# Softmax sums inverted through a DRAM round trip, with double-buffered `rec_wide`, for all batches but the last

A Trainium2 kernel in raw Bass, reviewed for correctness before it was run.

## The reference

~~~python
import numpy as np
import jax
import jax.numpy as jnp
def _softmax(x, axis=-1):
    return jax.nn.softmax(x, axis=axis)
def _gelu(x):
    return jax.nn.gelu(x, approximate=True)
def _silu(x):
    return jax.nn.silu(x)
def _sigmoid(x):
    return jax.nn.sigmoid(x)
def _layernorm(x, axis=-1, eps=1e-05):
    m = jnp.mean(x, axis=axis, keepdims=True)
    v = jnp.var(x, axis=axis, keepdims=True)
    return (x - m) / jnp.sqrt(v + eps)
def _scatter_add(tgt, idx, src, axis=0):
    return tgt.at[idx].add(src)
def _segment_sum(src, seg, n):
    return jax.ops.segment_sum(src, seg, n)
kernel_name = 'mk_prb_d1_jaxref_r4_d2ff12'
def setup_inputs(seed: int=0):
    np.random.seed(seed)
    _w = jnp.asarray
    def _L0_attn_setup():
        import jax, jax.numpy as jnp
        import numpy as np
        B, S, E, H = (2, 512, 256, 16)
        D = E // H
        NEG_INF = -1e+30
        def alibi_slopes(n_head):
            return jnp.asarray([2.0 ** (-8.0 * (i + 1) / n_head) for i in range(n_head)], dtype=jnp.float32)
        key = jax.random.key(seed)
        ks = jax.random.split(key, 5)
        scale = 0.02
        return {'x': jax.random.normal(ks[0], (B, S, E), dtype=jnp.float32), 'W_kqv': jax.random.normal(ks[1], (E, 3 * E), dtype=jnp.float32) * scale, 'b_kqv': jnp.zeros((3 * E,), dtype=jnp.float32), 'W_proj': jax.random.normal(ks[2], (E, E), dtype=jnp.float32) * scale, 'b_proj': jnp.zeros((E,), dtype=jnp.float32), 'slopes': alibi_slopes(H)}
    _L0_attn_in = _L0_attn_setup()
    def _L0_ffn_setup():
        import jax, jax.numpy as jnp
        import numpy as np
        key = jax.random.key(seed)
        k0, k1, k2, k3 = jax.random.split(key, 4)
        B, S, D, F, E = (8, 512, 256, 512, 8)
        x = jax.random.normal(k0, (B, S, D), dtype=jnp.float32)
        Wg = jax.random.normal(k1, (D, E), dtype=jnp.float32) * 0.02
        W1 = jax.random.normal(k2, (E, D, F), dtype=jnp.float32) * 0.02
        W2 = jax.random.normal(k3, (E, F, D), dtype=jnp.float32) * 0.02
        return {'x': x, 'Wg': Wg, 'W1': W1, 'W2': W2}
    _L0_ffn_in = _L0_ffn_setup()
    _d = {'L0_attn_x': _L0_attn_in['x'], 'L0_attn_W_kqv': _L0_attn_in['W_kqv'], 'L0_attn_b_kqv': _L0_attn_in['b_kqv'], 'L0_attn_W_proj': _L0_attn_in['W_proj'], 'L0_attn_b_proj': _L0_attn_in['b_proj'], 'L0_attn_slopes': _L0_attn_in['slopes'], 'L0_ffn_Wg': _L0_ffn_in['Wg'], 'L0_ffn_W1': _L0_ffn_in['W1'], 'L0_ffn_W2': _L0_ffn_in['W2']}
    _x0 = _d['L0_attn_x']
    _d['L0_attn_x'] = jax.random.normal(jax.random.fold_in(jax.random.key(seed), 1), (8, 512, 256), dtype=_x0.dtype)
    del _x0
    return _d
def reference(L0_attn_x, L0_attn_W_kqv, L0_attn_b_kqv, L0_attn_W_proj, L0_attn_b_proj, L0_attn_slopes, L0_ffn_Wg, L0_ffn_W1, L0_ffn_W2):
    def _L0_attn_ref(x, W_kqv, b_kqv, W_proj, b_proj, slopes):
        import jax, jax.numpy as jnp
        import numpy as np
        B, S, E, H = (2, 512, 256, 16)
        D = E // H
        NEG_INF = -1e+30
        def alibi_slopes(n_head):
            return jnp.asarray([2.0 ** (-8.0 * (i + 1) / n_head) for i in range(n_head)], dtype=jnp.float32)
        b, s, e = x.shape
        kqv = x @ W_kqv + b_kqv
        k, q, v = jnp.split(kqv, 3, axis=-1)
        k = k.reshape(b, s, H, D)
        q = q.reshape(b, s, H, D)
        v = v.reshape(b, s, H, D)
        attn = jnp.einsum('bqhd,bkhd->bhqk', q, k) * (1.0 / jnp.sqrt(jnp.float32(D)))
        i = jnp.arange(s)[:, None]
        j = jnp.arange(s)[None, :]
        rel = (j - i).astype(jnp.float32)
        bias = slopes[:, None, None] * jnp.tril(rel)
        bias = jnp.where(j > i, NEG_INF, bias)
        attn = jax.nn.softmax(attn + bias[None], axis=-1)
        y = jnp.einsum('bhqk,bkhd->bqhd', attn, v).reshape(b, s, e)
        return y @ W_proj + b_proj
    def _L0_ffn_ref(x, Wg, W1, W2):
        import jax, jax.numpy as jnp
        import numpy as np
        B, S, D = x.shape
        E = Wg.shape[1]
        T = B * S
        cap = max(1, T // E)
        xt = x.reshape(T, D)
        logits = xt @ Wg
        probs = jax.nn.softmax(logits, axis=-1)
        pT = probs.T
        _, top_idx = jax.lax.top_k(pT, cap)
        sel = jnp.zeros((E, T), dtype=bool).at[jnp.arange(E)[:, None], top_idx].set(True)
        masked = jnp.where(sel, pT, -jnp.inf)
        assigned = sel.any(axis=0)
        tok2exp = jnp.where(assigned, jnp.argmax(masked, axis=0), jnp.argmax(pT, axis=0))
        weights = jnp.take_along_axis(probs, tok2exp[:, None], axis=1)[:, 0]
        out = jnp.zeros_like(xt)
        for e in range(E):
            gate = jnp.where(tok2exp == e, weights, 0.0)
            h = jax.nn.gelu(xt @ W1[e], approximate=False) @ W2[e]
            out = out + gate[:, None] * h
        return out.reshape(B, S, D)
    x = L0_attn_x
    xn = _layernorm(x, axis=-1)
    x = x + _L0_attn_ref(xn, L0_attn_W_kqv, L0_attn_b_kqv, L0_attn_W_proj, L0_attn_b_proj, L0_attn_slopes) + _L0_ffn_ref(xn, L0_ffn_Wg, L0_ffn_W1, L0_ffn_W2)
    return x
_drawn_inputs = setup_inputs
def setup_inputs(seed=0):
    import zlib
    import numpy as np
    out = dict(_drawn_inputs(seed))
    spreads = {'L0_attn_b_kqv': (0.0, 0.278), 'L0_attn_b_proj': (0.0, 0.1)}
    factors = {'L0_ffn_Wg': 4.0, 'L0_ffn_W1': 3.803, 'L0_ffn_W2': 3.721, 'L0_attn_slopes': 2.909}
    for name, (base, spread) in spreads.items():
        noise = np.random.default_rng([zlib.crc32(name.encode()), seed]).standard_normal(out[name].shape)
        drawn = base * np.exp(spread * noise) if base else spread * noise
        out[name] = jnp.asarray(drawn.astype(out[name].dtype))
    for name, factor in factors.items():
        out[name] = (out[name] * factor).astype(out[name].dtype)
    return out
~~~

## The kernel before

This version passed the check below.

Parts that the change does not touch are left out, as marked.

~~~python
from contextlib import ExitStack
import concourse.bass as bass
from concourse import mybir
F32, F16, BF16 = mybir.dt.float32, mybir.dt.float16, mybir.dt.bfloat16
I32, U32 = mybir.dt.int32, mybir.dt.uint32
ALU = mybir.AluOpType
ACT = mybir.ActivationFunctionType
AX = mybir.AxisListType.X
P = 128
B, S, E, H, D = 8, 512, 256, 16, 16
T = B * S
NT = T // P
TB = S // P
EC = E // P
X, FF = 8, 512
FC = FF // P
CAP = T // X
SLOTS = 8
AHEAD = 6
TILES = NT + X
HG = 4
NG = H // HG
NP = H // 2
WS = 256.0
WQ = 16.0
SCORE = 1.0 / (4.0 * WQ * WQ)
POS = 32.0
SHIFT = 32768.0
NEG = -1e30 / SCORE
FAR_Q = -60000.0
EPS = 1e-5
HALF = 64
R_DATA = 3
BLOCKS = 3
ROWS = BLOCKS * D
R_SHIFT = R_DATA + ROWS
R_FREE = R_SHIFT + 2
QROWS = ROWS + 2
FARS = HALF - R_FREE
FAR = -(-S // (2 * FARS + 1))
MID = 256
VW = D + 1
ROW = 2 * E + 4
BITS = 30
ROUTED = 4
SCATTERS = ((5, 4), (6, 4))
YN = NG + 1
NO_TOKEN = 1 << 20
UNITS = [((0, 3),), ((1, 3),), ((0, 2), (0, 0)), ((1, 2), (1, 0)), ((0, 1), (1, 1))]
NU = len(UNITS)
PIECES = [(0, (0,)), (1, (0,)), (0, (1, 3)), (1, (1, 3)), (None, (2,))]
PARTS = [(c, j) for c in range(2) for j in range(len(PIECES))]
NSJ = len(PARTS)
SLOTS_ROW = NSJ * NG
LEAD = 10
STEPS = [(0, u) for u in (1, 8, 15, 22, 29, 36)] + [(n, u) for n in range(1, ROUTED) for u in (2, 8, 14)]
at_slot = lambda n, u: (n + u // SLOTS_ROW, u % SLOTS_ROW // NSJ, u % NSJ)
COUNT_AT = {at_slot(n, u): it for it, (n, u) in enumerate(STEPS)}
TOTAL_AT = {at_slot(n, u + 5): it for it, (n, u) in enumerate(STEPS)}
TAKE_AT = {at_slot(n, u + 6): it for it, (n, u) in enumerate(STEPS)}
assert 2 * len(STEPS) == BITS
UNITS_BY = lambda n, u: min((n * SLOTS_ROW + u + LEAD) // 2, NU * NG * (B - 1))
UNITS_AT = lambda n, u: range(UNITS_BY(n, u) if n + u else 0, UNITS_BY(n, u + 1))
TURN = SLOTS_ROW - LEAD + 1
PROJECT = {(2, 2): (0, (0, 1)), (2, 3): (0, (2, 3)), (2, 5): (1, (0, 1)), (2, 6): (1, (2, 3)),
           (2, 8): (2, (0, 1)), (2, 9): (2, (2, 3)), (3, 3): (3, (0, 1)), (3, 4): (3, (2, 3))}
RESIDUAL = {(2, 4): 0, (2, 7): 1, (3, 0): 2, (3, 5): 3}
W_AT = (0, 512, 1024, 896)
W_ALL = 1280
PIECES_AT = {3: (0,), 6: (1, 2, 3)}
NQ = 4
def layer(nc, x, w_kqv, b_kqv, w_proj, b_proj, slopes, wg, w1, w2, out):
    x_t = x.rearrange("b (t p) e -> b p t e", p=P)
    qk_d = [nc.dram_tensor(f"{n}_parts", [B, 2, r, NP * S], F16, kind="Internal").ap() for n, r in (("k", ROWS), ("q", QROWS))]
    xa_d = nc.dram_tensor("x_plus_attention", [T, E], F32, kind="Internal").ap()
    ws_d = nc.dram_tensor("expert_parts", [X, P, 2, 2, 1024], F16, kind="Internal").ap()
    xs_d = nc.dram_tensor("sorted_rows", [TILES * P, ROW // 2], I32, kind="Internal").ap()
    out_rows = out.rearrange("b s e -> (b s) e")
    xa_t = xa_d.rearrange("(b t p) e -> b p t e", p=P, t=TB)
    with ExitStack() as ctx:
        def sb(name, shape, dt):
            return ctx.enter_context(nc.sbuf_tensor(name, shape, dt))
        def sem(name):
            return ctx.enter_context(nc.semaphore(name))
        def sems(name, n=2):
            return [sem(f"{name}{i}") for i in range(n)]
        ps = ctx.enter_context(nc.psum_tensor("ps", [P, 8, 512], F32))
        bank = [ps[:, i, :] for i in range(8)]
# ... lines 89 to 100 left out
        sno = sb("sno", [P, TILES, X], F32)
        iot = sb("iot", [P, TILES * X], I32)
        tok = sb("tok", [P, NT], I32)
        w_h = sb("w_h", [P, EC, 3 * E + X], F16)
        w_l = sb("w_l", [P, EC, 3 * E + X], F16)
        bqk = sb("bqk", [P, 4], F32)
        wp = sb("wp", [P, NG, E], F32)
        sl = sb("sl", [P, 7, H], F32)
        slb = sb("slb", [P, 3, H], F16)
        qs = sb("qs", [P, 2, 2, NP, S], F16)
        ks = sb("ks", [P, 2, NP, S], F16)
        pr_all = sb("pr_all", [P, 8, W_ALL], F32)
        vt = sb("vt", [P, B, TB, H, VW], F32)
        xnp = sb("xnp", [P, NT, ROW], F16)
        ysb = sb("ysb", [P, 2, S], F32)
        yt = sb("yt", [P, S // 32, 32], F32)
        rec = sb("rec", [P, S // 32], F32)
        rec_wide = sb("rec_wide", [P, S], F32)
        yn = sb("yn", [P, YN, S], F32)
        xr = sb("xr", [P, TB, E], F32)
        mx = sb("mx", [P, 2, 2, NP, TB], F32)
        cc = sb("cc", [HALF, 2, P], F16)
        w_low = sb("w_low", [P, 2, 512], F16)
        lg = sb("lg", [P, NT, X], F32)
        pe8 = sb("pe8", [P, NT, X], F32)
        pr = sb("pr", [P, X, NT], F32)
        thr8 = sb("thr8", [P, X], F32)
        thr = sb("thr", [P, 1], F32)
        cand = sb("cand", [P, 3], F32)
        cnt1 = sb("cnt1", [P, 3], BF16)
# ... lines 131 to 134 left out
        r8 = sb("r8", [P, 6, X], F32)
        rr = [sb(f"rr{i}", [P, X, NT], F32) for i in range(3)]
        gtb = sb("gtb", [P, X, NT], BF16)
        prt = rr[0][:, :, :].rearrange("p e t -> p (e t)")
        third = rr[1][:, :, :].bitcast(BF16)[:, :, 0:NT]
        prt_e = prt.rearrange("p (e t) -> p e t", e=X)
        pos = sb("pos", [P, NT], I32)
        ecmp = sb("ecmp", [P, TILES, X], F32)
        eidf = sb("eidf", [P, TILES], F32)
        place = sb("place", [P, SLOTS], F32)
        codes = sb("codes", [P, TILES // SLOTS], I32)
        bvs = w_low[:, :, :].rearrange("p a b -> p (a b)").bitcast(F32)[:, 0:NG * 32].rearrange("p (g c) -> p g c", g=NG)
        posi = rec_wide[:, :].bitcast(I32)
        c_rows = ysb[:, 0, :].bitcast(F16)[:, 0:S]
        K_POS, K_ONES = slice(0, 3), slice(32, 34)
        K_FAR, Q_FAR = slice(64, 64 + 2 * FARS), slice(96, 96 + 2 * FARS)
        wk_f = yn[:, :, :].rearrange("p a b -> p (a b)")[:, 0:EC * (3 * E + X)].rearrange("p (k c) -> p k c", k=EC)
        flat = pr_all[:, :, :].rearrange("p a b -> p (a b)")
        at = [0]
        def cut(n_bytes, dt, pattern=None, **dims):
            n = n_bytes // 4
            v = flat[:, at[0]:at[0] + n]
            at[0] += n
            assert at[0] <= 8 * W_ALL
            v = v if dt == F32 else v.bitcast(dt)
            return v.rearrange(pattern, **dims) if pattern else v
        xin = [cut(4096, F32, "p (t e) -> p t e", t=TB) for _ in range(3)]
        xn = cut(4096, F32, "p (t e) -> p t e", t=TB)
# ... lines 163 to 191 left out
        w_split = sem("w_split")
        x_in, x_free = sems("x_in", 3), sem("x_free")
        stats = sem("stats")
        std_made = sem("std_made")
        xn_made, xw_made = sem("xn_made"), sem("xw_made")
        t_made, t_used = sem("t_made"), sem("t_used")
        qk_made, hi_made, lo_made = sem("qk_made"), sem("hi_made"), sem("lo_made")
        parts_out = [sems(f"parts_out{p}_", 4) for p in range(2)]
        v_made, v_used = sem("v_made"), sem("v_used")
        we_in, we_hi, we_lo, we_out = sems("we_in"), sem("we_hi"), sem("we_lo"), sems("we_out")
        sl_made, al_made, rows_in = sem("sl_made"), sem("al_made"), sems("rows_in", 3)
        lg_made, exp8, pr_made = sem("lg_made"), sem("exp8"), sem("pr_made")
        grp_in = [sems(f"grp_in{p}_", NG) for p in range(2)]
        xr_in, xa_out = sem("xr_in"), sem("xa_out")
        sm_made, max_made = sem("sm_made"), sem("max_made")
        ct_made, c_made, c_in = sem("ct_made"), sem("c_made"), sems("c_in")
        s_made, exp_made, sel_made = sem("s_made"), sem("exp_made"), sem("sel_made")
        y_zero, y_made, y_copied, y_normal = sem("y_zero"), sem("y_made"), sem("y_copied"), sem("y_normal")
        pj_made, xadd_made = sem("pj_made"), sem("xadd_made")
        cnt_made, tot_made = sem("cnt_made"), sem("tot_made")
        rt_dve, rt_pe = sem("rt_dve"), sem("rt_pe")
        pos_made, scattered, list_init, w1_in, w2_in = sem("pos_made"), sem("scattered"), sem("list_init"), sem("w1_in"), sem("w2_in")
        xs_in, tt_made, xT_made, h_made, hg_made, hh_made, hl_made, o_made, ob_made = (
            sems("xs_in", SLOTS), sem("tt_made"), sem("xT_made"), sem("h_made"), sem("hg_made"), sem("hh_made"),
            sem("hl_made"), sem("o_made"), sem("ob_made"))
        xg_in, ob_out = sems("xg_in", SLOTS), sems("ob_out", SLOTS)
        rec_made = sem("rec_made")
        consts = sem("consts")
        apart = sem("apart")
        zrows_in, bvs_zero, bias_made, wp_made = sem("zrows_in"), sem("bvs_zero"), sem("bias_made"), sem("wp_made")
        zeros, marks_read, tot_read = sem("zeros"), sem("marks_read"), sem("tot_read")
        prt_made, thr_made = sem("prt_made"), sem("thr_made")
        block = ctx.enter_context(nc.Block())
        def after(eng, signal, value):
            if not isinstance(value, int) or value > 0:
                eng.wait_ge(signal, value)
        def wait_apart(eng, signal, value):
            eng.wait_ge(signal, value)
            eng.sem_inc(apart, 1)
        def halves(st, rows):
            return [st[HALF * e + rows.start:HALF * e + rows.stop] for e in range(2)]
        @block.sync
        def _(sp):
# ... lines 235 to 241 left out
            sp.wait_ge(const_made, 11)
            for j in range(HG):
                sp.dma_start(wp[32 * j:32 * j + D, :, :],
                             w_proj.rearrange("(g j d) n -> j d g n", g=NG, d=D)[j]).then_inc(cst_in, 16)
            sp.wait_ge(bvs_zero, 1)
            for j in range(HG):
                sp.dma_start(bvs[32 * j:32 * j + D, :, D], b_kqv[2 * E:3 * E].rearrange("(g j d) -> j d g", j=HG, d=D)[j],
                             allow_slow_non_contiguous=True).then_inc(cst_in, 16)
            sp.dma_start(wp[D:D + 1, 0, :], b_proj[None, :]).then_inc(cst_in, 16)
            def zero_rows():
                for p in range(2):
                    for e in range(2):
                        sp.dma_start(qs[HALF * e:HALF * (e + 1), p, 1 - e],
                                     empty[HALF * e:HALF * (e + 1), 0:S][:, None, :].broadcast_to([HALF, NP, S])
                                     ).then_inc(zeros, 16)
                sp.dma_start(qk_d[1][:, :, ROWS:QROWS, :].rearrange("b a r m -> (b a) (r m)"),
                             empty[0:2 * B, 0:S][:, None, :].broadcast_to([2 * B, 2 * NP, S])).then_inc(zrows_in, 16)
            def constant_rows():
                sp.wait_ge(consts, 1)
                sp.wait_ge(zeros, 64)
                def constants(dst, src):
                    n = dst.shape[0]
                    sp.dma_start(dst, c_rows[src][:, None, :].broadcast_to([n, dst.shape[1], S])).then_inc(rows_in[0], 16)
                for e in range(2):
                    r0 = HALF * e
# ... lines 267 to 295 left out
            for n in range(B):
# ... lines 297 to 304 left out
                if 3 <= n <= 6:
                    r = (n - 3) // 2
                    sp.wait_ge(zrows_in, 16)
                    for c in range(4):
                        sp.wait_ge(parts_out[r][c], 32)
                    for g in (0, 1) if n % 2 else (2, 3):
                        load_group(r, g)
            for p in range(2):
# ... lines 313 to 315 left out
            def load_quarter(q):
                x_, a_, j = q // NQ, q % NQ // 2, q % 2
                after(sp, we_lo, q - 1)
                if a_ == 0:
                    sp.dma_start(wq[j], w1[x_, j * P:(j + 1) * P, :]).then_inc(we_in[j], 16)
                else:
                    sp.dma_start(wq[j].rearrange("p (k f) -> p k f", k=2),
                                 w2[x_, 2 * j * P:2 * (j + 1) * P, :]
                                 .rearrange("(k p) f -> p k f", p=P)).then_inc(we_in[j], 16)
            def store_quarter(q):
                x_, a_, j = q // NQ, q % NQ // 2, q % 2
                sp.wait_ge(we_lo, q + 1)
                for part in range(2):
                    sp.dma_start(ws_d[x_, :, part, a_, j * 512:(j + 1) * 512], wq_part[j][part]).then_inc(we_out[j], 16)
            def shift_rows(n):
                sp.wait_ge(c_made, n + 1)
                for e in range(2):
                    for r in range(2):
                        row = HALF * e + R_SHIFT + r
                        sp.dma_start(qs[row:row + 1, n % 2, e].rearrange("p c (t q) -> p (c t) q", q=P),
                                     cc[NP * TB * e:NP * TB * (e + 1), r, :]).then_inc(c_in[n % 2], 16)
            def store_sum(n):
                sp.wait_ge(xadd_made, TB * (n + 1))
                sp.dma_start(xa_t[n], xr[:, :, :]).then_inc(xa_out, 16)
            sp.wait_ge(v_made, NT)
            for q in range(2):
                load_quarter(q)
            for q in range(NQ):
                store_quarter(q)
                load_quarter(q + 2)
            shift_rows(0)
            for n in range(B):
                for g in range(NG):
                    q = NQ * (n + 1) + g
                    if NQ < q <= NQ * X:
                        store_quarter(q - 1)
                    if NQ * X > q + 1 and q > NQ:
                        load_quarter(q + 1)
                    if n == B - 1 and g == 0:
                        sp.wait_ge(scattered, 16 * NT)
                        for j in range(2):
                            sp.wait_ge(we_out[j], 32 * X * 2)
                        for a_ in range(2):
                            sp.dma_start(w1_sb[:, :, a_, :], ws_d[:, :, a_, 0, :].rearrange("x p w -> p x w")).then_inc(w1_in, 16)
                        sp.wait_ge(s_made, NSJ * NG * (B - 1))
                        sp.dma_start(w2_h, ws_d[:, :, 0, 1, :].rearrange("x p w -> p x w")).then_inc(w2_in, 16)
                        sp.dma_start(w2_l, ws_d[:, :, 1, 1, :].rearrange("x p w -> p x w")).then_inc(w2_in, 16)
                    if g == 3 and n < B - 1:
                        shift_rows(n + 1)
                    if g == 3 and n > 0:
                        store_sum(n - 1)
                        sp.wait_ge(xa_out, 16 * n)
                        load_x(n)
                    if n < B - 2:
                        sp.wait_ge(s_made, NSJ * (NG * n + g + 1))
                        load_group(n + 2, g)
            def load_tile(s, k, q):
                sp.dma_start(xs_sb[:, q, :].bitcast(I32), xs_d[bass.ds(s * P, P), :]).then_inc(xs_in[q], 16)
            sp.wait_ge(y_made, NG * B - 1)
            for q in range(SLOTS):
                load_tile(q, 0, q)
# ... lines 377 to 384 left out
        def _(pool):
# ... lines 386 to 455 left out
            step[0] += SLOTS
            mark(pool.memset(empty[:, 2 * E:2 * E + 2].bitcast(I32), NO_TOKEN))
            pool.sem_inc(consts, 1)
            halves_of_rows(4)
            pool.wait_ge(sl_made, 1)
            for e in range(2):
                mark(pool.tensor_copy(qs[0:3, e, 0], sl[0:3, 6, :].rearrange("p (c e) -> p e c", e=2)[:, e][:, :, None]
                                      .broadcast_to([3, NP, S])))
            pool.sem_inc(al_made, 2)
            for n in range(5, B):
                halves_of_rows(n)
            def expert_low(q):
                j = q % 2
                pool.wait_ge(we_hi, q + 1)
                pool.tensor_tensor(wq_part[j][1], wq[j], wq_part[j][0], ALU.subtract).then_inc(we_lo, 1)
            def normalise(G):
                pool.wait_ge(rec_made, G + 1)
                if G >= YN:
                    pool.wait_ge(pj_made, TB * ((G - YN) // NG + 1))
                pool.tensor_tensor(yn[:, G % YN, :], ysb[:, G % 2, :], rec_wide[:, :], ALU.mult).then_inc(y_normal, 1)
            def scatter(t):
                pool.indirect_dma_start(out=xs_d, out_offset=bass.IndirectOffsetOnAxis(ap=pos[:, t:t + 1].bitcast(U32), axis=0),
                                        in_=xnp[:, t, :].bitcast(I32), in_offset=None).then_inc(scattered, 16)
            pool.wait_ge(bias_made, 1)
            for q in range(NQ):
                expert_low(q)
            pool.dma_start(xs_d.rearrange("(s p) c -> p s c", p=P),
                           empty[:, :].bitcast(I32)[:, None, :].broadcast_to([P, TILES, ROW // 2])).then_inc(list_init, 16)
            sent = 0
            for n in range(B):
                if n == ROUTED + 1:
                    pool.wait_ge(pos_made, 1)
                    pool.wait_ge(list_init, 16)
                for g in range(NG):
                    G = NG * n + g
                    for c in range(2):
                        pool.wait_ge(exp_made, NSJ * G + (c + 1) * len(PIECES))
                        h0 = HG * (g % 2) + 2 * c
                        for h in (h0, h0 + 1):
                            c0 = h * W_ALL if h < 7 else h * W_ALL + P - S
                            v = flat[:, c0:c0 + 3 * S].rearrange("p (t q) -> p t q", q=S)
                            v = v[:, :, 0:P] if h < 7 else v[:, :, S - P:S]
                            pool.affine_select(out=v, in_=v, compare_op=ALU.is_ge, fill=0.0, base=0,
                                               pattern=[[0, 3], [1, P]], channel_multiplier=-1).then_inc(sel_made, 1)
                        v = pr_all[:, h0:h0 + 2, W_AT[3]:W_AT[3] + P]
                        pool.affine_select(out=v, in_=v, compare_op=ALU.is_ge, fill=0.0, base=0,
                                           pattern=[[0, 2], [1, P]], channel_multiplier=-1).then_inc(sel_made, 1)
                        if c == 0 and n < X - 1:
                            expert_low(NQ * (n + 1) + g)
                    if G >= 2:
                        normalise(G - 2)
                    for row, each in SCATTERS:
                        for _ in range(each if row == n else 0):
                            scatter(sent)
                            sent += 1
# ... lines 511 to 513 left out
            def tile_c(s, k, q):
                token = xs_sb[:, q, 2 * E:2 * E + 2].bitcast(U32)
                wait_apart(pool, xs_in[q], 16 * (k + 1))
                pool.indirect_dma_start(out=xg[:, q, :], out_offset=None, in_=xa_d,
                                        in_offset=bass.IndirectOffsetOnAxis(ap=token, axis=0),
                                        bounds_check=T - 1, oob_is_err=False).then_inc(xg_in[q], 16)
# ... lines 520 to 541 left out
        def _(act):
# ... lines 543 to 567 left out
            for n in range(B):
                def hi(c):
                    act.wait_ge(qk_made, 4 * n + c + 1)
                    after(act, parts_out[n % 2][c], 32 * (n // 2))
                    act.activation(pt[n % 2][c][:, 0, :], bank[2 + c], ACT.Identity, bias=bqk[:, c:c + 1]).then_inc(hi_made, 1)
                if n < B - 3:
                    act.wait_ge(x_free, n + 1)
                    act.dma_start(xin[n % 3], x_t[n + 3]).then_inc(x_in[n % 3], 16)
                for c in range(4):
                    hi(c)
                    if n < B - 1 and c == 2:
                        take_rows(n + 1)
                if n < B - 2:
# ... lines 581 to 586 left out
            act.wait_ge(lg_made, 1)
            act.activation(pe8[:, :, :], lg[:, :, :], ACT.Exp).then_inc(exp8, 1)
            def expert_high(q):
                j = q % 2
                act.wait_ge(we_in[j], 16 * (q // 2 + 1))
                after(act, we_out[j], 32 * (q // 2))
                act.activation(wq_part[j][0], wq[j], ACT.Copy, scale=WS)
                act.activation(wq[j], wq[j], ACT.Copy, scale=WS).then_inc(we_hi, 1)
            def copy_y(G):
                act.wait_ge(y_made, G + 1)
                after(act, y_normal, G - 1)
                act.activation(ysb[:, G % 2, :], bank[6], ACT.Copy).then_inc(y_copied, 1)
            for q in range(NQ):
                expert_high(q)
            for n in range(B):
                for g in range(NG):
                    G = NG * n + g
                    after(act, y_made, G - 1)
                    for k, (c, j) in enumerate(PARTS):
                        v = NSJ * G + k
                        h0, (e, ts) = HG * (g % 2) + 2 * c, PIECES[j]
                        src, c0 = bank[4 + v % 2], W_AT[ts[0]]
                        if e is None:
                            src, dst = src.rearrange("p (e n) -> p e n", e=2), pr_all[:, h0:h0 + 2, c0:c0 + S // 2]
                        else:
                            dst = pr_all[:, h0 + e, c0:c0 + S]
                        act.wait_ge(s_made, v + 1)
                        act.activation(dst, src, ACT.Exp, scale=SCORE).then_inc(exp_made, 1)
                        if k == 8 and G >= 1:
                            copy_y(G - 1)
                        if k == 5 and n < X - 1:
                            expert_high(NQ * (n + 1) + g)
            copy_y(NG * B - 1)
            def gelu(s, q):
                act.wait_ge(h_made, s + 1)
                after(act, hl_made, s - 1)
                act.activation(hg[:, q, :], bank[2 + q], ACT.Gelu, scale=1.0 / WS).then_inc(hg_made, 1)
                act.wait_ge(hg_made, s + 1)
                after(act, o_made, s - 1)
                act.activation(hh[:, q, 0, :], hg[:, q, :], ACT.Copy).then_inc(hh_made, 1)
            gelu(0, 0)
            gelu(1, 1)
            with act.Fori(1, TILES // 2) as k:
# ... lines 630 to 632 left out
        def _(dve):
# ... lines 634 to 638 left out
            def measure(n):
# ... lines 640 to 642 left out
                mark(last)
                after(dve, std_made, n)
                for t in range(TB):
                    last = dve.bn_aggr(mv[:, t, :], bst[:, t, :])
                last.then_inc(stats, 1)
            def normal_rows(n):
                dve.wait_ge(std_made, n + 1)
                mark(dve.reciprocal(rstd[:, :], std[:, :]))
                after(dve, xw_made, n)
                for t in range(TB):
                    last = dve.tensor_scalar(xn[:, t, :], xin[n % 3][:, t, :], mv[:, t, 0:1], rstd[:, t:t + 1],
                                             ALU.subtract, ALU.mult)
                last.then_inc(xn_made, 1)
                dve.wait_ge(xn_made, n + 1)
# ... lines 657 to 696 left out
            dve.wait_ge(consts, 2)
            bc = lambda ap: ap[:, :, None].broadcast_to([P, NT, X])
            mark(dve.tensor_reduce(r32[:, 0, :], lg[:, :, :], AX, ALU.max))
            mark(dve.tensor_tensor(lg[:, :, :], lg[:, :, :], bc(r32[:, 0, :]), ALU.subtract))
# ... lines 701 to 704 left out
            def row_max(n1, g, k):
# ... lines 706 to 708 left out
                if k == NU - 1:
                    last = dve.tensor_reduce(mx[:, n1 % 2, :, 2 * g:2 * g + 2, 1],
                                             ps[:, 2 * (u % 2):2 * (u % 2) + 2, :].rearrange("p e (c n) -> p e c n", c=2),
                                             AX, ALU.max)
                for c, t in UNITS[k][:0 if k == NU - 1 else None]:
                    w = P * (t + 1)
                    last = dve.tensor_reduce(mx[:, n1 % 2, :, 2 * g + c, t], ps[:, 2 * (u % 2):2 * (u % 2) + 2, c0:c0 + w],
# ... lines 716 to 718 left out
            def make_shift(n1):
                dve.wait_ge(ct_made, n1 + 1)
                if n1 >= 1:
                    dve.wait_ge(c_in[(n1 - 1) % 2], 64 * ((n1 - 1) // 2 + 1))
                v = bank[7][0:HALF, 256:256 + P]
                mark(dve.tensor_scalar(cc[:, 0, :], v, -1.0 / SHIFT, None, ALU.mult))
                dve.scalar_tensor_tensor(out=cc[:, 1, :], in0=v, scalar=-1.0 / SHIFT, in1=cc[:, 0, :],
                                         op0=ALU.mult, op1=ALU.subtract).then_inc(c_made, 1)
            def invert(G):
                dve.wait_ge(y_copied, G + 1)
                mark(dve.transpose(yt[:, :, :].rearrange("p b c -> p (b c)"), ysb[:, G % 2, :]))
                mark(dve.reciprocal(rec[:, :], yt[:, :, D]))
                after(dve, y_normal, G)
                dve.transpose(rec_wide[:, :], rec[:, :, None].broadcast_to([P, S // 32, 32])
                              ).then_inc(rec_made, 1)
            def residual(n, t, src):
                dve.wait_ge(xr_in, 16 * (n + 1))
                dve.wait_ge(pj_made, TB * n + t + 1)
                dve.tensor_tensor(xr[:, t, :], src, xr[:, t, :], ALU.add).then_inc(xadd_made, 1)
            for g in range(NG):
                for k in range(NU):
                    row_max(0, g, k)
            make_shift(0)
            dve.wait_ge(exp8, 1)
            mark(dve.tensor_reduce(r32[:, 1, :], pe8[:, :, :], AX, ALU.add))
            mark(dve.reciprocal(r32[:, 2, :], r32[:, 1, :]))
            mark(dve.tensor_tensor(pr[:, :, :].rearrange("p e t -> p t e"), pe8[:, :, :], bc(r32[:, 2, :]), ALU.mult))
            dve.sem_inc(pr_made, 1)
            def turn_back():
                dve.wait_ge(prt_made, 1)
                mark(dve.tensor_copy(prt, bank[7][:, 0:256]))
            def bisect_count(it):
                mark(dve.tensor_tensor(cand[:, :].bitcast(U32), thr[:, :].bitcast(U32).broadcast_to([P, 3]), bits[:, it, :],
                                       ALU.bitwise_or))
                with nc.allow_low_precision("counts up to 256 are exact"):
                    for j, marks in enumerate((hit, gtb, third)):
                        last = dve.tensor_scalar(marks[:, :, :], prt_e, cand[:, j:j + 1], None,
                                                 ALU.is_ge, ALU.add, accum_out=cnt1[:, j:j + 1])
                last.then_inc(cnt_made, 1)
            def bisect_take(it):
                dve.wait_ge(tot_made, it + 1)
                mark(dve.tensor_scalar(acc[:, :], bank[7][:, 384:387], float(CAP), None, ALU.is_ge))
                dve.sem_inc(tot_read, 1)
                for j in range(3):
                    mark(dve.copy_predicated(thr[:, :], acc[:, j:j + 1], cand[:, j:j + 1]))
                if it == BITS // 2 - 1:
                    dve.sem_inc(thr_made, 1)
            e8 = lambda ap: ap[:, :, None].broadcast_to([P, X, NT])
            t32 = lambda ap: ap[:, None, :].broadcast_to([P, X, NT])
            by_t = lambda ap: ap[:, :, :].rearrange("p e t -> p t e")
            TT = lambda *a, **k: mark(dve.tensor_tensor(*a, **k))
            def offsets(dst, k):
                dve.wait_ge(rt_pe, k)
                mark(dve.tensor_copy(rr[2][:, :, :], bank[7][:, 256:512].rearrange("p (e t) -> p e t", e=X)))
                fl = lambda a_: a_[:, :, :].rearrange("p e t -> p (e t)")
                mark(dve.tensor_tensor_scan(fl(dst), fl(seg), fl(rr[2]), 0.0, ALU.mult, ALU.add))
                mark(dve.tensor_copy(r8[:, 2, :], dst[:, :, NT - 1]))
                TT(dst[:, :, :], dst[:, :, :], rr[2][:, :, :], ALU.subtract)
# ... lines 777 to 808 left out
            def weigh():
                TT(rr[1][:, :, :], hit[:, :, :], pr[:, :, :], ALU.mult)
                mark(dve.tensor_reduce(r32[:, 3, :], by_t(rr[1]), AX, ALU.max))
                mark(dve.tensor_scalar(r32[:, 3, :], r32[:, 3, :], 1.0 / WS, None, ALU.mult))
                offsets(rr[0], 2)
            def lay_tiles():
                TT(rr[1][:, :, :], e8(r8[:, 2, :]), lim[:, :, :], ALU.is_gt)
                mark(dve.tensor_reduce(r8[:, 3, :], rr[1][:, :, :], AX, ALU.add))
                mark(dve.memset(r8[:, 0, :], 1.0))
                mark(dve.tensor_tensor_scan(r8[:, 4, :], r8[:, 0, :], r8[:, 3, :], 0.0, ALU.mult, ALU.add))
                TT(r8[:, 5, :], r8[:, 4, :], r8[:, 3, :], ALU.subtract)
                mark(dve.tensor_scalar(r8[:, 5, :], r8[:, 5, :], float(P), None, ALU.mult))
            def place_tokens():
                TT(rr[0][:, :, :], rr[0][:, :, :], e8(r8[:, 5, :]), ALU.add)
                TT(rr[0][:, :, :], rr[0][:, :, :], hit[:, :, :], ALU.mult)
                mark(dve.tensor_reduce(r32[:, 4, :], by_t(rr[0]), AX, ALU.add))
                mark(dve.tensor_copy(pos[:, :], r32[:, 4, :]))
                mark(dve.tensor_copy(xnp[:, :, 2 * E:2 * E + 2].bitcast(I32).rearrange("p t a -> p (t a)"), tok[:, :]))
                mark(dve.tensor_copy(xnp[:, :, 2 * E + 2:].bitcast(F32).rearrange("p t a -> p (t a)"), r32[:, 3, :]))
                dve.sem_inc(pos_made, 1)
            def list_experts():
                dve.wait_ge(list_init, 16)
                TT(ecmp[:, :, :], r8[:, 4, :][:, None, :].broadcast_to([P, TILES, X]), sno[:, :, :], ALU.is_le)
                mark(dve.tensor_reduce(eidf[:, :], ecmp[:, :, :], AX, ALU.add))
                mark(dve.tensor_scalar(eidf[:, :], eidf[:, :], float(X - 1), None, ALU.min))
                groups = lambda ap: ap.rearrange("p (a s) -> p a s", s=SLOTS)
                TT(groups(eidf[:, :]), groups(eidf[:, :]), place[:, None, :].broadcast_to([P, TILES // SLOTS, SLOTS]),
                   ALU.mult)
                mark(dve.tensor_reduce(r8[:, 0, 0:TILES // SLOTS], groups(eidf[:, :]), AX, ALU.add))
                mark(dve.tensor_copy(codes[:, :], r8[:, 0, 0:TILES // SLOTS]))
                dve.sem_inc(pos_made, 1)
            routing = {(0, 2): mark_ties, (0, 6): places_left, (1, 0): pick, (1, 2): rank, (1, 6): choose, (2, 1): weigh,
                       (2, 8): lay_tiles, (3, 3): place_tokens, (3, 7): list_experts}
            for n in range(B):
                for g in range(NG):
                    for k in range(NSJ):
                        u = NSJ * g + k
                        for m in UNITS_AT(n, u):
                            row_max(1 + m // (NU * NG), m // NU % NG, m % NU)
                        if n < B - 1 and u == TURN + 1:
                            make_shift(n + 1)
                        if k == 2 and NG * n + g >= 2:
                            invert(NG * n + g - 2)
                        if n > 0 and (g, k) in RESIDUAL:
                            residual(n - 1, RESIDUAL[g, k], bank[7][:, 0:E])
                        if (n, g, k) == (0, 0, 1):
                            turn_back()
                        if (n, g, k) in TAKE_AT:
                            bisect_take(TAKE_AT[n, g, k])
                        if (n, g, k) in COUNT_AT:
                            bisect_count(COUNT_AT[n, g, k])
                        if n == ROUTED and (g, k) in routing:
                            routing[g, k]()
            def take_x(s, q):
# ... lines 863 to 867 left out
            def combine(s, k, q):
                dve.wait_ge(o_made, s + 1)
                dve.wait_ge(xg_in[q], k * 16 + 16)
                after(dve, ob_out[q], k * 16)
                dve.scalar_tensor_tensor(out=ob[:, q, :], in0=bank[4 + q % 2][:, 0:E],
                                         scalar=xs_sb[:, q, 2 * E + 2:].bitcast(F32), in1=xg[:, q, :],
                                         op0=ALU.mult, op1=ALU.add).then_inc(ob_made, 1)
            def steps(s, k, tiles, more=SLOTS):
                for q in range(tiles):
# ... lines 877 to 897 left out
        def _(pe):
# ... lines 899 to 917 left out
            W = (w_h, w_l)
# ... lines 919 to 932 left out
            pe.wait_ge(v_used, NT)
            pe.wait_ge(cst_in, 16 * (2 * HG + 1))
            for g in range(NG):
                last = pe.matmul(bank[7][0:32, 0:E], bvs[:, g, :], wp[:, g, :], start=(g == 0), stop=(g == NG - 1))
# ... lines 937 to 989 left out
            def project(n, t, groups, dst, begin=True):
                pe.wait_ge(y_normal, NG * n + groups[-1] + 1)
                for g in groups:
                    last = pe.matmul(dst, yn[:, (NG * n + g) % YN, t * P:(t + 1) * P], wp[:, g, :], start=(begin and g == 0),
# ... lines 994 to 1008 left out
            def turn_limits():
                pe.wait_ge(thr_made, 1)
                pe.transpose(bank[7][:, 0:P], thr[:, 0:1].broadcast_to([P, P]), idf[:, :]).then_inc(prt_made, 1)
            pe.wait_ge(rows_in[0], 16 * 8)
            pe.wait_ge(zeros, 64)
# ... lines 1014 to 1028 left out
            for n in range(B):
                for g in range(NG):
                    G = NG * n + g
# ... lines 1032 to 1110 left out
            pe.wait_ge(w2_in, 32)
            pe.wait_ge(y_copied, NG * B)
            def steps(s, k, more=SLOTS):
                experts = experts_of(k) + (experts_of(k + 1, 2) if more == SLOTS else [])
# ... lines 1115 to 1124 left out
_INS = ['L0_attn_x', 'L0_attn_W_kqv', 'L0_attn_b_kqv', 'L0_attn_W_proj', 'L0_attn_b_proj', 'L0_attn_slopes',
        'L0_ffn_Wg', 'L0_ffn_W1', 'L0_ffn_W2']
def kernel(**inputs):
# ... lines 1128 to 1133 left out
    for name in _INS:
        a = _np.ascontiguousarray(inputs[name])
        arrays[f"in_{name}_dram"] = a
        args.append(nc.dram_tensor(f"in_{name}_dram", a.shape, _mybir.dt.from_np(a.dtype), kind="ExternalInput").ap())
    args.append(nc.dram_tensor("out_0_dram", (B, S, E), _mybir.dt.float32, kind="ExternalOutput").ap())
# ... lines 1139 to 1142 left out
~~~

## The change

For the first 28 head groups, the two Vector transposes are replaced by DMA work. ACT sends the four rows of sums to DRAM, and SP reads them back spread over 128 partitions. Vector then takes one small reciprocal, and SP broadcasts the inverses into `rec_wide`. The last four groups keep the transpose path, `rec_wide` gets two halves, and `yt` moves into a part of `ks` that is free by then.

~~~diff
--- before.py
+++ after.py
@@ -44,8 +44,9 @@
 BITS = 30
 ROUTED = 4
 SCATTERS = ((5, 4), (6, 4))
 YN = NG + 1
+SPREAD = NG * (B - 1)
 NO_TOKEN = 1 << 20
 UNITS = [((0, 3),), ((1, 3),), ((0, 2), (0, 0)), ((1, 2), (1, 0)), ((0, 1), (1, 1))]
 NU = len(UNITS)
 PIECES = [(0, (0,)), (1, (0,)), (0, (1, 3)), (1, (1, 3)), (None, (2,))]
@@ -72,8 +73,9 @@
 def layer(nc, x, w_kqv, b_kqv, w_proj, b_proj, slopes, wg, w1, w2, out):
     x_t = x.rearrange("b (t p) e -> b p t e", p=P)
     qk_d = [nc.dram_tensor(f"{n}_parts", [B, 2, r, NP * S], F16, kind="Internal").ap() for n, r in (("k", ROWS), ("q", QROWS))]
     xa_d = nc.dram_tensor("x_plus_attention", [T, E], F32, kind="Internal").ap()
+    sum_d, inv_d = [nc.dram_tensor(n, [2, HG, S], F32, kind="Internal").ap() for n in ("sums", "inverses")]
     ws_d = nc.dram_tensor("expert_parts", [X, P, 2, 2, 1024], F16, kind="Internal").ap()
     xs_d = nc.dram_tensor("sorted_rows", [TILES * P, ROW // 2], I32, kind="Internal").ap()
     out_rows = out.rearrange("b s e -> (b s) e")
     xa_t = xa_d.rearrange("(b t p) e -> b p t e", p=P, t=TB)
@@ -112,11 +114,12 @@
         pr_all = sb("pr_all", [P, 8, W_ALL], F32)
         vt = sb("vt", [P, B, TB, H, VW], F32)
         xnp = sb("xnp", [P, NT, ROW], F16)
         ysb = sb("ysb", [P, 2, S], F32)
-        yt = sb("yt", [P, S // 32, 32], F32)
         rec = sb("rec", [P, S // 32], F32)
-        rec_wide = sb("rec_wide", [P, S], F32)
+        sums = sb("sums_spread", [P, S // 32], F32)
+        rec_wide = sb("rec_wide", [P, 2, S], F32)
+        yt = ks[:, 0, 0:2].rearrange("p c n -> p (c n)").bitcast(F32).rearrange("p (a b) -> p a b", b=32)
         yn = sb("yn", [P, YN, S], F32)
         xr = sb("xr", [P, TB, E], F32)
         mx = sb("mx", [P, 2, 2, NP, TB], F32)
         cc = sb("cc", [HALF, 2, P], F16)
@@ -143,9 +146,9 @@
         eidf = sb("eidf", [P, TILES], F32)
         place = sb("place", [P, SLOTS], F32)
         codes = sb("codes", [P, TILES // SLOTS], I32)
         bvs = w_low[:, :, :].rearrange("p a b -> p (a b)").bitcast(F32)[:, 0:NG * 32].rearrange("p (g c) -> p g c", g=NG)
-        posi = rec_wide[:, :].bitcast(I32)
+        posi = rec_wide[:, 0, :].bitcast(I32)
         c_rows = ysb[:, 0, :].bitcast(F16)[:, 0:S]
         K_POS, K_ONES = slice(0, 3), slice(32, 34)
         K_FAR, Q_FAR = slice(64, 64 + 2 * FARS), slice(96, 96 + 2 * FARS)
         wk_f = yn[:, :, :].rearrange("p a b -> p (a b)")[:, 0:EC * (3 * E + X)].rearrange("p (k c) -> p k c", k=EC)
@@ -215,8 +218,9 @@
             sems("xs_in", SLOTS), sem("tt_made"), sem("xT_made"), sem("h_made"), sem("hg_made"), sem("hh_made"),
             sem("hl_made"), sem("o_made"), sem("ob_made"))
         xg_in, ob_out = sems("xg_in", SLOTS), sems("ob_out", SLOTS)
         rec_made = sem("rec_made")
+        sum_out, sum_in, inv_made, inv_out, rec_in = sem("sum_out"), sem("sum_in"), sem("inv_made"), sem("inv_out"), sems("rec_in")
         consts = sem("consts")
         apart = sem("apart")
         zrows_in, bvs_zero, bias_made, wp_made = sem("zrows_in"), sem("bvs_zero"), sem("bias_made"), sem("wp_made")
         zeros, marks_read, tot_read = sem("zeros"), sem("marks_read"), sem("tot_read")
@@ -336,8 +340,21 @@
                                      cc[NP * TB * e:NP * TB * (e + 1), r, :]).then_inc(c_in[n % 2], 16)
             def store_sum(n):
                 sp.wait_ge(xadd_made, TB * (n + 1))
                 sp.dma_start(xa_t[n], xr[:, :, :]).then_inc(xa_out, 16)
+            def spread_sums(G):
+                sp.wait_ge(sum_out, 16 * (G + 1))
+                after(sp, inv_made, G)
+                sp.dma_start(sums[:, :], sum_d[G % 2].rearrange("j (c w) -> (j c) w", w=S // 32)).then_inc(sum_in, 16)
+            def spread_inverses(G):
+                sp.wait_ge(inv_made, G + 1)
+                after(sp, rec_in[G % 2], 64 * (G // 2))
+                sp.dma_start(inv_d[G % 2].rearrange("j (c w) -> (j c) w", w=S // 32), rec[:, :]).then_inc(inv_out, 16)
+                sp.wait_ge(inv_out, 16 * (G + 1))
+                after(sp, y_normal, G - 1)
+                for j in range(HG):
+                    sp.dma_start(rec_wide[32 * j:32 * j + 32, G % 2, :], inv_d[G % 2, j].partition_broadcast(32)
+                                 ).then_inc(rec_in[G % 2], 16)
             sp.wait_ge(v_made, NT)
             for q in range(2):
                 load_quarter(q)
             for q in range(NQ):
@@ -346,12 +363,19 @@
             shift_rows(0)
             for n in range(B):
                 for g in range(NG):
                     q = NQ * (n + 1) + g
+                    spread = 0 <= NG * n + g - 2 < SPREAD
+                    if spread:
+                        spread_sums(NG * n + g - 2)
                     if NQ < q <= NQ * X:
                         store_quarter(q - 1)
                     if NQ * X > q + 1 and q > NQ:
                         load_quarter(q + 1)
+                    if g == 3 and n < B - 1:
+                        shift_rows(n + 1)
+                    if spread:
+                        spread_inverses(NG * n + g - 2)
                     if n == B - 1 and g == 0:
                         sp.wait_ge(scattered, 16 * NT)
                         for j in range(2):
                             sp.wait_ge(we_out[j], 32 * X * 2)
@@ -359,10 +383,8 @@
                             sp.dma_start(w1_sb[:, :, a_, :], ws_d[:, :, a_, 0, :].rearrange("x p w -> p x w")).then_inc(w1_in, 16)
                         sp.wait_ge(s_made, NSJ * NG * (B - 1))
                         sp.dma_start(w2_h, ws_d[:, :, 0, 1, :].rearrange("x p w -> p x w")).then_inc(w2_in, 16)
                         sp.dma_start(w2_l, ws_d[:, :, 1, 1, :].rearrange("x p w -> p x w")).then_inc(w2_in, 16)
-                    if g == 3 and n < B - 1:
-                        shift_rows(n + 1)
                     if g == 3 and n > 0:
                         store_sum(n - 1)
                         sp.wait_ge(xa_out, 16 * n)
                         load_x(n)
@@ -468,12 +490,15 @@
                 j = q % 2
                 pool.wait_ge(we_hi, q + 1)
                 pool.tensor_tensor(wq_part[j][1], wq[j], wq_part[j][0], ALU.subtract).then_inc(we_lo, 1)
             def normalise(G):
-                pool.wait_ge(rec_made, G + 1)
+                if G < SPREAD:
+                    pool.wait_ge(rec_in[G % 2], 64 * (G // 2 + 1))
+                else:
+                    pool.wait_ge(rec_made, G - SPREAD + 1)
                 if G >= YN:
                     pool.wait_ge(pj_made, TB * ((G - YN) // NG + 1))
-                pool.tensor_tensor(yn[:, G % YN, :], ysb[:, G % 2, :], rec_wide[:, :], ALU.mult).then_inc(y_normal, 1)
+                pool.tensor_tensor(yn[:, G % YN, :], ysb[:, G % 2, :], rec_wide[:, G % 2, :], ALU.mult).then_inc(y_normal, 1)
             def scatter(t):
                 pool.indirect_dma_start(out=xs_d, out_offset=bass.IndirectOffsetOnAxis(ap=pos[:, t:t + 1].bitcast(U32), axis=0),
                                         in_=xnp[:, t, :].bitcast(I32), in_offset=None).then_inc(scattered, 16)
             pool.wait_ge(bias_made, 1)
@@ -595,8 +620,12 @@
             def copy_y(G):
                 act.wait_ge(y_made, G + 1)
                 after(act, y_normal, G - 1)
                 act.activation(ysb[:, G % 2, :], bank[6], ACT.Copy).then_inc(y_copied, 1)
+            def send_sums(G):
+                act.wait_ge(y_copied, G + 1)
+                after(act, sum_in, 16 * (G - 1))
+                act.dma_start(sum_d[G % 2], ysb[D:P:32, G % 2, :]).then_inc(sum_out, 16)
             for q in range(NQ):
                 expert_high(q)
             for n in range(B):
                 for g in range(NG):
@@ -613,8 +642,10 @@
                         act.wait_ge(s_made, v + 1)
                         act.activation(dst, src, ACT.Exp, scale=SCORE).then_inc(exp_made, 1)
                         if k == 8 and G >= 1:
                             copy_y(G - 1)
+                        if k == 9 and 1 <= G <= SPREAD:
+                            send_sums(G - 1)
                         if k == 5 and n < X - 1:
                             expert_high(NQ * (n + 1) + g)
             copy_y(NG * B - 1)
             def gelu(s, q):
@@ -728,10 +759,14 @@
                 dve.wait_ge(y_copied, G + 1)
                 mark(dve.transpose(yt[:, :, :].rearrange("p b c -> p (b c)"), ysb[:, G % 2, :]))
                 mark(dve.reciprocal(rec[:, :], yt[:, :, D]))
                 after(dve, y_normal, G)
-                dve.transpose(rec_wide[:, :], rec[:, :, None].broadcast_to([P, S // 32, 32])
+                dve.transpose(rec_wide[:, G % 2, :], rec[:, :, None].broadcast_to([P, S // 32, 32])
                               ).then_inc(rec_made, 1)
+            def invert_spread(G):
+                dve.wait_ge(sum_in, 16 * (G + 1))
+                after(dve, inv_out, 16 * G)
+                dve.reciprocal(rec[:, :], sums[:, :]).then_inc(inv_made, 1)
             def residual(n, t, src):
                 dve.wait_ge(xr_in, 16 * (n + 1))
                 dve.wait_ge(pj_made, TB * n + t + 1)
                 dve.tensor_tensor(xr[:, t, :], src, xr[:, t, :], ALU.add).then_inc(xadd_made, 1)
@@ -846,9 +881,11 @@
                         for m in UNITS_AT(n, u):
                             row_max(1 + m // (NU * NG), m // NU % NG, m % NU)
                         if n < B - 1 and u == TURN + 1:
                             make_shift(n + 1)
-                        if k == 2 and NG * n + g >= 2:
+                        if k == 6 and 0 <= NG * n + g - 2 < SPREAD:
+                            invert_spread(NG * n + g - 2)
+                        if k == 2 and NG * n + g - 2 >= SPREAD:
                             invert(NG * n + g - 2)
                         if n > 0 and (g, k) in RESIDUAL:
                             residual(n - 1, RESIDUAL[g, k], bank[7][:, 0:E])
                         if (n, g, k) == (0, 0, 1):
~~~

## The check

The check is the build for the chip, then a run in the instruction-level simulator with its race detector on. The run must end, and the outputs must be finite and agree with the reference within bounds. The ways it can end:

A. it passes
B. a data race: two accesses to the same memory (SBUF, PSUM or DRAM) that nothing orders, a PSUM bank conflict among them
C. a semaphore race: a wait that different increments can meet, or an increment or clear that is not ordered with a wait and can change what the wait sees
D. deadlock or hang: instructions wait on each other for ever, whether the build finds the cycle, the simulator stops, or the run times out
E. NaN or inf turns up in an output or on the way
F. wrong values: finite, but they differ from the reference by more than the check allows
G. a read of memory that was never written or still holds another tile's data, or an access out of bounds
H. the build refuses the kernel: no space, an operand or instruction that the hardware rules do not allow, or a check of the builder such as low-precision accumulation
I. the chip stops the program with an error

## The review, before the run

**`sum_out` (least trusted).** ACT issues `send_sums(G)` in its loop G+1 at `k == 9`, all on one semaphore. SP waits `sum_out >= 16 * (G + 1)`. For that wait to mean that send G has landed, send G+1 must be ordered after the landing of send G or after SP's wait for it.

The guard is `after(act, sum_in, 16 * (G - 1))`. For send G+1 it becomes `sum_in >= 16*G`, which proves only that spread G-1 has finished. These other paths into send G+1 give no more:
- `copy_y(G+1)` waits `y_normal >= G`, so normalise G-1 is done.
- `expert_high` in ACT loop G+2 waits for `load_quarter(NQ+G+2)` and `store_quarter(NQ+G)`. Both are issued in SP iteration G+1, after `spread_sums(G-1)`.
- `shift_rows(n+1)` follows `spread_sums(4n+1)` but gates nothing before the scores of loop 4n+4.

For G=0, nothing orders send 1 after send 0 or after SP's wait for send 0. For G=0, send 1 has no `sum_in` wait at all, because the value is 0. The wait for 16 can therefore be met by send 0, send 1 or a mix.

The Trainium skill's page "DMA: Bandwidth & Descriptors" says that DMAs on one queue do not complete in order and asks for one semaphore per in-flight slot. By its rule a [4, 512] copy uses four engines, so 12 of the 16 are credited at once. Two such sends in flight reach 24. `rec_in`, `x_in`, `grp_in` and `xs_in` all have one semaphore per slot; `sum_out` does not.

**`rec` at the switch of paths.** `invert_spread(G)` guards with `after(dve, inv_out, 16 * G)`. `invert(28)` writes `rec` with `mark(dve.reciprocal(rec[:, :], yt[:, :, D]))` after waiting only `y_copied >= 29`. SP's store of `rec` for G=27 ends at `inv_out = 448`. The chain through `y_copied` reaches `y_normal >= 27`, hence `inv_out >= 432` only. `after(dve, y_normal, G)` comes after the write. This is a second unordered pair, a data race, but late in the run.

**Checked and found ordered.**
- `sum_in`: spread G waits `inv_made >= G`, and DVE reached that only after `sum_in >= 16*G`. This also protects `sums`.
- `inv_out`: SP waits for each store before going on.
- `rec_in`: four DMAs give 64 per group and parity, and the previous round is awaited before the next.
- `rec_wide`: the DMA waits `y_normal >= G-1`, so the last reader of that half is done. `invert(28)` waits `y_normal >= 28` before its wide transpose.
- `rec_made`: normalise 28 to 31 wait for 1 to 4.
- `sum_d` and `inv_d` reuse: awaited through `sum_in` and `rec_in`.
- `ysb`: `copy_y(G+2)` waits `y_normal >= G+1`, which follows the sums' round trip.
- `yt` over `ks[:, 0, 0:2]`: 2 KiB. Parity 0 is last read for batch 6, and `y_copied >= 29` follows that. An alias in the omitted lines cannot be excluded.

**Deadlock.** SP's `shift_rows(n+1)` now precedes `spread_inverses`. `make_shift` runs at `u == 32`, which is g=3, k=2, before `invert_spread` at k=6. `load_quarter` also precedes the inverse wait. Residual 3 at (3,5) precedes k=6. No cycle found.

**Values and layout.** `(j c) w` with w=16 gives 128 partitions. The store uses the same order, and row j broadcast over 32 partitions matches the heads in `ysb`. All 128 partitions of `rec_wide` are written. `ysb[D:P:32]` selects partitions 16, 48, 80 and 112, the sums. A DMA may take a stepped dim 0.

**Space.** `yt` leaves, a second `rec_wide` half comes in, and `sums` adds 64 bytes per partition.

The first fault in run order is `sum_out`, if the detector treats DMAs of one queue as unordered. Otherwise the `rec` overwrite should be reported.

A 10%, B 30%, C 47%, D 3%, E 1%, F 3%, G 2%, H 4%, I 0%

Forecast: C.

## The result

The version failed with a semaphore race.

~~~text
SemaphoreRace: Activation (I-2265) increments semaphore 212:sum_out from 16 to 32 and is not ordered after SP (I-292)'s wait for it >= 16, which can be met by Activation (I-2236) (incremented it to 16) and also by this update: on hardware the wait may pass after either.
~~~

## The repair

A later version passed the same check. Against the failing version:

~~~diff
--- before.py
+++ after.py
@@ -213,19 +213,19 @@
         pj_made, xadd_made = sem("pj_made"), sem("xadd_made")
         cnt_made, tot_made = sem("cnt_made"), sem("tot_made")
         rt_dve, rt_pe = sem("rt_dve"), sem("rt_pe")
         pos_made, scattered, list_init, w1_in, w2_in = sem("pos_made"), sem("scattered"), sem("list_init"), sem("w1_in"), sem("w2_in")
         xs_in, tt_made, xT_made, h_made, hg_made, hh_made, hl_made, o_made, ob_made = (
             sems("xs_in", SLOTS), sem("tt_made"), sem("xT_made"), sem("h_made"), sem("hg_made"), sem("hh_made"),
             sem("hl_made"), sem("o_made"), sem("ob_made"))
         xg_in, ob_out = sems("xg_in", SLOTS), sems("ob_out", SLOTS)
         rec_made = sem("rec_made")
-        sum_out, sum_in, inv_made, inv_out, rec_in = sem("sum_out"), sem("sum_in"), sem("inv_made"), sem("inv_out"), sems("rec_in")
+        sum_out, sum_in, inv_made, inv_out, rec_in = sems("sum_out"), sem("sum_in"), sem("inv_made"), sem("inv_out"), sems("rec_in")
         consts = sem("consts")
         apart = sem("apart")
         zrows_in, bvs_zero, bias_made, wp_made = sem("zrows_in"), sem("bvs_zero"), sem("bias_made"), sem("wp_made")
         zeros, marks_read, tot_read = sem("zeros"), sem("marks_read"), sem("tot_read")
         prt_made, thr_made = sem("prt_made"), sem("thr_made")
         block = ctx.enter_context(nc.Block())
         def after(eng, signal, value):
             if not isinstance(value, int) or value > 0:
                 eng.wait_ge(signal, value)
@@ -336,19 +336,19 @@
                 for e in range(2):
                     for r in range(2):
                         row = HALF * e + R_SHIFT + r
                         sp.dma_start(qs[row:row + 1, n % 2, e].rearrange("p c (t q) -> p (c t) q", q=P),
                                      cc[NP * TB * e:NP * TB * (e + 1), r, :]).then_inc(c_in[n % 2], 16)
             def store_sum(n):
                 sp.wait_ge(xadd_made, TB * (n + 1))
                 sp.dma_start(xa_t[n], xr[:, :, :]).then_inc(xa_out, 16)
             def spread_sums(G):
-                sp.wait_ge(sum_out, 16 * (G + 1))
+                sp.wait_ge(sum_out[G % 2], 16 * (G // 2 + 1))
                 after(sp, inv_made, G)
                 sp.dma_start(sums[:, :], sum_d[G % 2].rearrange("j (c w) -> (j c) w", w=S // 32)).then_inc(sum_in, 16)
             def spread_inverses(G):
                 sp.wait_ge(inv_made, G + 1)
                 after(sp, rec_in[G % 2], 64 * (G // 2))
                 sp.dma_start(inv_d[G % 2].rearrange("j (c w) -> (j c) w", w=S // 32), rec[:, :]).then_inc(inv_out, 16)
                 sp.wait_ge(inv_out, 16 * (G + 1))
                 after(sp, y_normal, G - 1)
                 for j in range(HG):
@@ -618,19 +618,19 @@
                 act.activation(wq_part[j][0], wq[j], ACT.Copy, scale=WS)
                 act.activation(wq[j], wq[j], ACT.Copy, scale=WS).then_inc(we_hi, 1)
             def copy_y(G):
                 act.wait_ge(y_made, G + 1)
                 after(act, y_normal, G - 1)
                 act.activation(ysb[:, G % 2, :], bank[6], ACT.Copy).then_inc(y_copied, 1)
             def send_sums(G):
                 act.wait_ge(y_copied, G + 1)
                 after(act, sum_in, 16 * (G - 1))
-                act.dma_start(sum_d[G % 2], ysb[D:P:32, G % 2, :]).then_inc(sum_out, 16)
+                act.dma_start(sum_d[G % 2], ysb[D:P:32, G % 2, :]).then_inc(sum_out[G % 2], 16)
             for q in range(NQ):
                 expert_high(q)
             for n in range(B):
                 for g in range(NG):
                     G = NG * n + g
                     after(act, y_made, G - 1)
                     for k, (c, j) in enumerate(PARTS):
                         v = NSJ * G + k
                         h0, (e, ts) = HG * (g % 2) + 2 * c, PIECES[j]
@@ -751,18 +751,19 @@
                 dve.wait_ge(ct_made, n1 + 1)
                 if n1 >= 1:
                     dve.wait_ge(c_in[(n1 - 1) % 2], 64 * ((n1 - 1) // 2 + 1))
                 v = bank[7][0:HALF, 256:256 + P]
                 mark(dve.tensor_scalar(cc[:, 0, :], v, -1.0 / SHIFT, None, ALU.mult))
                 dve.scalar_tensor_tensor(out=cc[:, 1, :], in0=v, scalar=-1.0 / SHIFT, in1=cc[:, 0, :],
                                          op0=ALU.mult, op1=ALU.subtract).then_inc(c_made, 1)
             def invert(G):
                 dve.wait_ge(y_copied, G + 1)
+                dve.wait_ge(inv_out, 16 * SPREAD)
                 mark(dve.transpose(yt[:, :, :].rearrange("p b c -> p (b c)"), ysb[:, G % 2, :]))
                 mark(dve.reciprocal(rec[:, :], yt[:, :, D]))
                 after(dve, y_normal, G)
                 dve.transpose(rec_wide[:, G % 2, :], rec[:, :, None].broadcast_to([P, S // 32, 32])
                               ).then_inc(rec_made, 1)
             def invert_spread(G):
                 dve.wait_ge(sum_in, 16 * (G + 1))
                 after(dve, inv_out, 16 * G)
                 dve.reciprocal(rec[:, :], sums[:, :]).then_inc(inv_made, 1)
~~~

## Which parts matter

Each of these was run through the same check:

- only the part of the repair at lines 760 to 760 (from `mark(dve.transpose(yt[:, :, :].rearrange("p b c -> p (b c)"), ysb[:, G`) of the failing version: failed with a semaphore race, as before
- the repair without its part at lines 760 to 760 (from `mark(dve.transpose(yt[:, :, :].rearrange("p b c -> p (b c)"), ysb[:, G`) of the failing version: failed with a data race ("RaceCondition: Single-core race (core 0) / WRITE(rec) without proper synchronization with prior op READ(rec) that updates inv_out to 448, but this WRITE only waited on inv_out >= 432. The prior op is SDMA packets on HWDGE queue of SP (qSPDynamicHW) engines 0,1,2,3,4,5,6,7,8,9,10,11,12,13,14,15 (#533 on engine 0). / Prior Instruction I-923 :  SP DMACopy wait:S[rec_in1]>=832 out=[dt.float32@inverses_set+2048:[[16, 128], [1, 16]]] in=[dt.float32@rec_set:[[16, 128], [1, 16]]] queue=qSPDynamicHW mode=Copy oob_is_err=True cce_op=AluOpType.bypass single_packet=")

## Why

**The fault.** All 28 sends of sums increment one semaphore: `act.dma_start(sum_d[G % 2], ysb[D:P:32, G % 2, :]).then_inc(sum_out, 16)`. SP waits for send G by total, with `sp.wait_ge(sum_out, 16 * (G + 1))`. That total stands for send G only if send G+1 cannot increment before send G has landed, for which it is enough that SP's wait on send G has passed first.

The only guard written for this is `after(act, sum_in, 16 * (G - 1))`. In send G it proves that the reads of groups 0 to G-2 have landed. That is enough for reusing the DRAM slot `sum_d[G % 2]`, which group G-2 used last. It says nothing about whether send G-1 has landed or SP's wait for it has passed.

**How the message arises.** `send_sums(0)` runs in ACT's loop at G = 1, `k == 9`, and takes `sum_out` from 0 to 16. By that count it is I-2236. `send_sums(1)` runs at G = 2, `k == 9`, and takes it from 16 to 32, so it is I-2265. Its guard value is 16 * 0 = 0, and `after` emits no wait for 0.

SP's wait for 16 can only be `spread_sums(0)`, in SP's iteration 2. Nothing that ACT waits on by then requires SP to have passed it. So the second send may add to the semaphore while SP still waits, and the wait for 16 may be met by parts of both. For later groups the guard leaves the same one-group gap, because it trails by two groups while the semaphore needs it to trail by one.

**What removes it.** The lines that make `sum_out` a pair, increment `sum_out[G % 2]` and wait for `16 * (G // 2 + 1)` remove the race. On one semaphore of the pair, the send after G is send G+2. Its guard is `sum_in >= 16 * (G + 1)`, so the read of group G has landed. SP issued that read after its wait on `sum_out[G % 2]`. The unchanged guard now covers both the slot and the semaphore, so this is a cure and not a silencing.

**The second, separate fault.** `dve.wait_ge(inv_out, 16 * SPREAD)` in `invert` has nothing to do with the semaphore race; alone it failed "as before". The pair of semaphores alone got past that race and then met a data race on `rec`.

The message's numbers fit `spread_inverses(27)`: its guard is 64 * (27 // 2) = 832 on `rec_in[1]`, and its store takes `inv_out` to 16 * 28 = 448. `invert(28)` then writes `rec` on the transpose path, where only 432 was known to have arrived. The added wait asks for 16 * 28 = 448 before that write. Both parts are needed to pass.

**Not settled.** Tightening the ACT guard to `16 * G` instead of splitting the semaphore was not run. The part of the `rec` message shown does not name the writing instruction; `invert(28)` follows from the counts and from the line whose removal exposes it. The other parts of the change, such as the `yt` alias over `ks`, the second half of `rec_wide` and the moved `shift_rows`, stand unchanged in the version that passed.

## On a chip

It could do harm: the Trainium skill's "DMA: Bandwidth & Descriptors" says that two DMAs in flight on one semaphore can satisfy a wait before the first has landed, and that a transfer on few engines credits its unused share at once. SP would then read stale or unwritten sums from `sum_d` and spread wrong inverses. This rests on that page and the code; no chip run is shown, and since most of a group's work lies between two sends, the first must still be in flight when the second begins to count for it to matter.

## The review in hindsight

The review chose C and named the semaphore that the tool named. The deciding step was to put in G = 0: "send 1 has no `sum_in` wait at all, because the value is 0". It also tested the indirect paths through `copy_y`, `expert_high` and `shift_rows`, and found that none ties ACT's second send to SP's first wait. Comparing `sum_out` with the per-slot semaphores `rec_in`, `x_in`, `grp_in` and `xs_in` pointed at the later repair.

It also found the second fault with the right numbers, 448 needed and 432 known. A partial run confirmed it.

The review hedged with "if the detector treats DMAs of one queue as unordered". The quoted skill page says that on the chip completion is not ordered within a queue, but nothing printed before the run says whether the detector follows the chip there, so keeping a share on B was reasonable.

## What to carry to other kernels

When a cumulative semaphore counts DMAs, find for each wait the next increment and prove that it is ordered after that wait, or after the landing of the DMA that the wait stands for; put in the first trips, where guards with value 0 vanish. A guard that protects a two-slot buffer may trail by two trips, and then it does not by itself protect one semaphore shared by both slots. Where a kernel switches from one path to another over a shared buffer, check the first trip of the new path against the last DMA of the old one.
